# A change to a kernel

A Trainium2 kernel in raw Bass. Each change is traced through the code before it is run; then its result is given, and at the end why.

## The inputs

From the reference program:

~~~python
kernel_name = 'mk_conv_attn_hybrid_d4_conv_nhwc768_r4_7e69f8'
~~~

The reference program's inputs, by name, type and shape:

~~~text
x: float32 [8, 16, 16, 192]
L0_conv_qkv_w: float32 [192, 576]
L0_conv_qkv_b: float32 [576]
L0_conv_proj_w: float32 [192, 192]
L0_conv_proj_b: float32 [192]
L0_conv_rel_pos_h: float32 [27, 16]
L0_conv_rel_pos_w: float32 [27, 16]
L0_conv_norm1_w: float32 [192]
L0_conv_norm1_b: float32 [192]
L0_conv_norm2_w: float32 [192]
L0_conv_norm2_b: float32 [192]
L0_conv_fc1_w: float32 [192, 768]
L0_conv_fc1_b: float32 [768]
L0_conv_fc2_w: float32 [768, 192]
L0_conv_fc2_b: float32 [192]
L1_conv_w_qkv: float32 [192, 576]
L1_conv_b_qkv: float32 [576]
L1_conv_w_proj: float32 [192, 192]
L1_conv_b_proj: float32 [192]
L1_conv_rel_pos_h: float32 [63, 16]
L1_conv_rel_pos_w: float32 [63, 16]
L2_attn_W_kqv: float32 [192, 576]
L2_attn_b_kqv: float32 [576]
L2_attn_W_proj: float32 [192, 192]
L2_attn_b_proj: float32 [192]
L2_ffn_router_w: float32 [8, 192]
L2_ffn_w1: float32 [8, 512, 192]
L2_ffn_w2: float32 [8, 192, 512]
L3_attn_w_qkv: float32 [192, 576]
L3_attn_w_out: float32 [192, 192]
L3_attn_b_out: float32 [192]
L3_ffn_w_router: float32 [4, 192]
L3_ffn_gamma1: float32 [192]
L3_ffn_beta1: float32 [192]
L3_ffn_w1: float32 [1344, 192]
L3_ffn_b1: float32 [1344]
L3_ffn_w2: float32 [384, 960]
L3_ffn_b2: float32 [384]
~~~

## The kernel

This version passes the check below. Parts that the changes do not touch are left out, as marked.

~~~python
from contextlib import ExitStack
import numpy as np
import concourse.bass as bass
from concourse import mybir
F32 = mybir.dt.float32
BF16 = mybir.dt.bfloat16
ALU = mybir.AluOpType
ACT = mybir.ActivationFunctionType
AX = mybir.AxisListType
B, HH, WW, D = 8, 16, 16, 192
NTOK = HH * WW
HEADS, HD = 12, 16
QUADS, QH = 3, 4
IMGS = 2
TURNS = B // IMGS
T = IMGS * NTOK
TT = T // 128
# ... lines 18 to 20 left out
RR = 16
# ... lines 22 to 25 left out
MLP = 4 * D
NM = MLP // 128
E2, I2 = 8, 512
TILES = 2 * B * NTOK // 128 + E2 - 1
# ... lines 30 to 32 left out
FIRST = (2 * LATE * 128 - E2 * 127) // 128
REST = TILES - FIRST
SAFE = FIRST + 2 * TT + E2 - 1
# ... lines 36 to 42 left out
class Attn:
    def __init__(self, name, scale, rel=0, pad=False, causal=False, merge=False):
# ... lines 45 to 57 left out
        firsts += [[] for _ in range(len(seconds) - len(firsts))]
# ... lines 59 to 63 left out
        self.last = {b: max([u for u, c in self.front.items() if c == b], default=-1) for b in (0, 2)}
L0 = Attn("l0", HD ** -0.5, rel=WS, pad=True, merge=True)
L1 = Attn("l1", HD ** -0.5, rel=HH, merge=True)
L2 = Attn("l2", HD ** -0.5, causal=True, merge=True)
L3 = Attn("l3", D ** -0.5)
L4 = Attn("l4", HD ** -0.5)
LAYERS = L0, L1, L2, L3
# ... lines 71 to 86 stand in the diff
        self.sem = {n: ctx.enter_context(nc.semaphore(f"{loop}_{n}")) for n in names}
        self.per = {n: per.get(n, 1) for n in names}
        self.made = dict.fromkeys(names, 0)
class Port:
    def __init__(self, signals):
        self.s = signals
        self.seen = dict.fromkeys(signals.sem, 0)
# ... lines 94 to 96 left out
    def stage(self, turn, coming=None, rounds=0, looping=False):
        self.turn, self.coming, self.rounds, self.looping = turn, coming, rounds, looping
        self.starting = False
        self.seen["dve_step"] = 0
    def next(self, name, n=1):
        self.seen[name] += n
        return self.s.sem[name], self.rounds * self.s.per[name] + self.seen[name]
# ... lines 104 to 114 left out
    def adds(self, name):
        self.s.made[name] += self.looping
        return self.s.sem[name], 1
    def own(self, name):
        self.seen[name] += 1
        return self.s.sem[name], self.seen[name]
NAMES = ["dve_step", "var_ready", "rstd_ready", "gvar_ready", "grstd_ready", "rows_ready", "turned", "xt_ready",
# ... lines 122 to 126 left out
NAMES_B = ["dve_step", "pool_step", "var_ready", "rstd_ready", "rows_ready", "y_normed", "y_ready", "xg_ready", "turned", "xt_ready",
# ... lines 128 to 140 left out
def start_a(q, run, jobs):
    first, a1, a2, a3 = jobs
    for _ in first(q, 0):
        pass
    run(q, L0, 0, START_A, n=first(q, 1))
def round_a(q, run, jobs, more):
    first, a1, a2, a3 = jobs
    run(q, L0, 1, WITH_A1_L0, c=a1(q, 0))
    run(q, L1, 0, WITH_A1_L1, c=a1(q, 1))
    run(q, L1, 1, WITH_A2, c=a2(q, 0))
    run(q, L2, 0, WITH_A2, c=a2(q, 1))
    run(q, L2, 1, WITH_A3_L2, c=a3(q, 0), n=first(q, 0) if more else None)
    if more:
        run(q, L0, 0, WITH_A3_L0, c=a3(q, 1), n=first(q, 1))
def start_b(q, run, jobs, ahead=None):
    first, hidden, b1, b2 = jobs
    started = ahead or [first(q, im) for im in range(IMGS)]
    for _ in started[0]:
        pass
    for _ in range(FIRST_HOPS):
        next(started[1], None)
    run(q, L3, 0, PLAIN, n=started[1])
# ... lines 163 to 176 left out
    run(q, L3, 1, WITH_B1_NEXT, c=b1(q, 0), n=ahead[0])
    run(q, L4, 0, WITH_B1_HIDDEN, c=b1(q, 1), n=ahead[1], h=hidden(q, 0))
# ... lines 179 to 182 left out
        for _ in b2(q, 1):
# ... lines 184 to 199 left out
def program(nc, a, out, per):
    with ExitStack() as ctx:
        def sb(name, *shape, dt=F32):
            return ctx.enter_context(nc.sbuf_tensor(name, list(shape), dt))
        def sem(name):
            return ctx.enter_context(nc.semaphore(name))
# ... lines 206 to 245 left out
        gate = sb("gate", 128, IMGS, 2, E3)
        ones = sb("ones", 128, 128)
# ... lines 248 to 251 left out
        hid = zone[:, 0:NM * NTOK].rearrange("p (m t) -> p m t", m=NM)
        hids = [hid, relt[:, :, :, :].rearrange("p i s t -> p (i s) t")]
        z0 = NM * NTOK
# ... lines 255 to 279 left out
        q3, k3 = (lw[:, i * 1536:(i + 1) * 1536].rearrange("p (i s t) -> p i s t", i=IMGS, s=QUADS) for i in range(2))
        v3 = lw[:, 3072:4608].rearrange("p (i k h d) -> p i k h d", i=IMGS, k=2, h=HEADS)
# ... lines 282 to 300 left out
        both = sb("both", 128, ALL, E2)
# ... lines 302 to 308 left out
        table = sb("table", 1, 3, TILES, dt=mybir.dt.int32)
# ... lines 310 to 312 left out
        fc2 = sb("fc2", 128, NM, D)
        n2, n3 = 2 * MLP, 2 * MLP + NM * 2 * D
        ffn1 = rw[0:CH + 1, 0:n2].rearrange("p (c n) -> p c n", c=2)
        ffn2 = rw[:, n2:n3].rearrange("p (m f n) -> p m f n", m=NM, f=2)
        ffn2a = rw[0:CH + 1, n3:n3 + 4 * D].rearrange("p (c f n) -> p c f n", c=2, f=2)
        cols = sb("cols", CH + 1, 2, 4)
        gb3 = sb("gb3", 128, 2, D)
        ident = sb("ident", 128, 128)
# ... lines 321 to 334 stand in the diff
            "blank", "zeroed", "route_step", "chosen", "rank_mm", "rank_read", "placed", "scattered"))
        tabled, turned, xts_ready, up_mm, hds_ready, down_mm, y_ready, combined = (sem(n) for n in (
            "tabled", "turned", "xts_ready", "up_mm", "hds_ready", "down_mm", "y_ready",
            "combined"))
        w_in = [sem(f"w_in{i}") for i in range(4)]
        tile_in = [sem(f"tile_in{i}") for i in range(4)]
        tile_out = [sem(f"tile_out{i}") for i in range(4)]
        gathered = [[sem(f"gathered{i}{im}") for im in range(IMGS)] for i in range(2)]
        placed_rows = nc.dram_tensor("rows_by_expert", ((PLACES * E2 + E2 - 1) * 128, D), F32, kind="Internal").ap()
        sbb = Signals(nc, ctx, "b", NAMES_B, per.get("b", {}))
        def even(loads):
            parts = []
            for dst, src in loads:
                parts += [(dst[0:CH], src[0:CH]), (dst[CH:], src[CH:])] if dst.shape[0] == CH + 1 else [(dst, src)]
            return parts
        loads_qkv = even([(ident[:, :], a["ident"]), (cols[:, :, :], a["cols"]), (one16[:, :], a["one16"]), (wts["l0"], a["lw0"])])
        loads_rel = [(rw[:, 0:n0], a["relw0"]), (winrow[:, :], a["winrow"]), (es["l0"], a["es0"]), (epad[:, :], a["epad"]),
                     (kpad, a["kpad"]), (vpad[:, :, :], a["vpad"]), (tri[:, :], a["tri"])]
        loads_rest = even([(fc1[:, :, :], a["fc1"]), (fc2[:, :, :], a["fc2"]), (fc2b[:, :], a["fc2b"]),
# ... lines 354 to 365 left out
        def _(sp):
            tokens = a["x"].rearrange("(t p) d -> p t d", p=128)
            sp.dma_start(xall[:, 0:TT, :], tokens[:, 0:TT, :]).then_inc(ld_x, 16)
            for dst, src in loads_qkv:
                sp.dma_start(dst, src).then_inc(ld_qkv, 16)
            for dst, src in loads_rel:
                sp.dma_start(dst, src).then_inc(ld_rel, 16)
            for dst, src in loads_rest:
                sp.dma_start(dst, src).then_inc(ld_rest, 16)
            sp.dma_start(xall[:, TT:, :], tokens[:, TT:, :]).then_inc(ld_x_rest, 16)
            sp.wait_ge(blank, 1)
            for e in range(E2):
                rows = placed_rows[e * PLACES * 128:(e + 1) * PLACES * 128, :]
                sp.dma_start(rows.rearrange("(p n) d -> p (n d)", p=128), late[:, 0:PLACES * D]).then_inc(zeroed, 16)
            sp.dma_start(placed_rows[PLACES * E2 * 128:, :].rearrange("(p n) d -> p (n d)", p=128), late[:, 0:(E2 - 1) * D])\
                .then_inc(zeroed, 16)
            sp.wait_ge(sa.sem["proj_mm"], (TURNS - 1) * 3 * IMGS + 2 * IMGS)
            sp.dma_start(moe2[:, 0:EARLY * 4 * D], a["moe2"][:, 0:EARLY * 4 * D]).then_inc(ld_moe, 16)
            sp.wait_ge(sa.sem["v_mm"], TURNS * 3 * IMGS)
            sp.dma_start(moe2[:, EARLY * 4 * D:], a["moe2"][:, EARLY * 4 * D:]).then_inc(ld_moe, 16)
            sp.wait_ge(tabled, 1)
            sp.wait_ge(scattered, 16 * 2 * LATE)
            def fetch(k):
                if k >= 4:
                    sp.wait_ge(turned, k - 3)
                place = sp.value_load(table[0:1, 0, k:k + 1], min_val=0, max_val=(PLACES * E2 + E2 - 2) * 128)
                sp.dma_start(xin[k % 4], placed_rows[bass.ds(place, 128), :]).then_inc(tile_in[k % 4], 16)
                if k >= 4:
                    sp.wait_ge(up_mm, k - 3)
                row = sp.value_load(table[0:1, 2, k:k + 1], min_val=0, max_val=CH * (E2 - 1))
                sp.dma_start(moe1[:, k % 4, :, :], a["moe1"][bass.ds(row, CH), :, :]).then_inc(w_in[k % 4], 16)
            for k in range(FIRST):
                fetch(k)
            sp.wait_ge(tabled, 2)
            sp.wait_ge(scattered, 16 * 2 * ALL)
            for k in range(FIRST, TILES):
                fetch(k)
                if k == FIRST + 4:
# ... lines 404 to 409 stand in the diff
                sp.wait_ge(sbb.sem["turn_end"], (t + 1) * IMGS)
                sp.dma_start(out.rearrange("(t p) d -> p t d", p=128)[:, bass.ds(t * TT, TT), :],
                             turn_x(t)).then_inc(stored, 16)
            sp.wait_ge(stored, 16 * TURNS)
        @block.tensor
        def _(pe):
            def mm(o, w, m, start=True, stop=True):
                return pe.matmul(o, w, m, start=start, stop=stop)
            def fill(o):
                mm(o.rearrange("p (f k) -> p f k", f=2), ident[:, :], ident[:, :].unsqueeze(1).to_broadcast([128, 2, 128]))
            def paired(q, l, im):
# ... lines 421 to 423 left out
                def first_scores(u, at):
# ... lines 425 to 427 left out
                    for j in range(2):
                        r0 = 32 * (2 * (i % 2) + j)
                        r, rr = slice(r0, r0 + 32), slice(r0, r0 + 32)
                        if kind == "pads":
                            o = ps[:, b + j, 0:NPAD]
                            if at == 0:
                                last = mm(o, qb[r, im, s, 128:NTOK], kpad[r, s, :], True, False)
                            else:
                                last = mm(o, relt[rr, im, s, 128:NTOK], epad[rr, :], False, True)
# ... lines 437 to 444 left out
                        elif l.rel and at % 2:
                            last = mm(o, relt[rr, im, s, hs], es[l.name][rr, :], False, True)
                        else:
                            last = mm(o, qb[r, im, s, hs], kb[r, im, s, :], True, not l.rel)
                    return last
                def second_scores(u, at):
# ... lines 451 to 453 left out
                    for j in range(2):
# ... lines 455 to 457 left out
                        if kind == "pads":
                            ks = slice(half * BLOCK, (half + 1) * BLOCK)
                            o = ps[0:BLOCK, b + j, half * EDGE:(half + 1) * EDGE]
                            if at % 2 == 0:
                                last = mm(o, kpad[r, s, ks], qm[r, s, INNER:], True, False)
                            else:
                                last = mm(o, epad[rr, ks], relt[rr, im, s, INNER:], False, True)
# ... lines 465 to 470 left out
                        elif l.rel and at % 2:
                            last = mm(o, es[l.name][rr, hs], relt[rr, im, s, :], False, True)
                        else:
                            last = mm(o, kb[r, im, s, hs], qm[r, s, :], True, not l.rel)
                    return last
                def mask(b, front):
                    o = ps[:, b, :].rearrange("p (f k) -> p f k", f=2)[:, :, 0:128]
                    w, m = (ident16, tri16) if front else (tri16, ident16)
                    pe.matmul(o, w[:, :], m[:, :].unsqueeze(1).to_broadcast([128, 2, 128]), start=True, stop=False,
# ... lines 480 to 536 left out
                def warm():
                    if len(valued) < 2:
                        fill(ps[:, 4, NTOK:T])
                    elif len(valued) == 2:
                        fill(ps[:, 5, NTOK:T])
                    else:
                        fill(ps[:, 2, 0:NTOK])
                def piece(kind, k):
                    if kind == "S":
                        if k == 0:
                            if l.rel:
                                pe.wait_ge(*q.next("strips_ready"))
                            if l.pad:
                                pe.wait_ge(*q.next("packed"))
                                pe.wait_ge(const_ready, 1)
                            q.mark()
                        scores(k)
                    elif kind == "T":
# ... lines 555 to 572 left out
            def quad_b(l, xi, s, bank, at):
                for c in range(2):
                    last = mm(ps[:, bank, at:at + NTOK], wts[l.name][:, c, s * 128:(s + 1) * 128], xi[:, c, :],
                              c == 0, c == 1)
                return last
            def value_rows(l, xi, bank):
                for i in range(2):
                    for c in range(2):
                        last = mm(ps[:, bank, i * D:(i + 1) * D], xi[:, c, i * 128:(i + 1) * 128],
                                  wts[l.name][:, c, 768:768 + D], c == 0, c == 1)
                return last
            def qkv_a(q, l, im):
# ... lines 585 to 599 left out
                if l.rel:
# ... lines 601 to 604 left out
                    for half in range(2):
                        pe.wait_ge(*q.next("v_ready" if half else "k12_ready"))
                        fill(ps[:, 6 + half, 0:NTOK])
# ... lines 608 to 614 left out
                    for half in range(2):
                        pe.wait_ge(*q.next("rel_ready"))
                        fill(ps[:, 6 + half, 0:NTOK])
                        o = ps[:, 6 + half, 0:QUADS * 128].rearrange("p (s h w) -> p s h w", s=QUADS, h=HH)
                        for k in range(8):
                            at = 8 * half + k
                            last = pe.matmul(o[:, :, :, k], rwt[:, 1, at % l.rel, :], qi[:, :, :, at],
                                             start=k == 0, stop=True, skip_group_check=True)
                        last.then_inc(*q.adds("rel_mm"))
                        yield
# ... lines 625 to 630 stand in the diff
                    for i in range(2):
                        last = pe.transpose(ps[0:CH + 1, 6 + c, i * 128:(i + 1) * 128],
# ... lines 633 to 638 stand in the diff
            def project(q, l, im):
                for i in range(2):
                    t0 = im * NTOK + i * 128
                    for c in range(2):
                        last = mm(ps[:, 6, i * D:(i + 1) * D], xt[:, c, t0:t0 + 128], wp[:, LAYERS.index(l), c, :],
# ... lines 644 to 646 left out
            def ranks(t0, t1, n):
                pe.wait_ge(chosen, n)
                o = ps[:, 7, NTOK:NTOK + (t1 - t0) * E2]
                last = mm(o, prior[:, :], both[:, t0:t1, :].rearrange("p i e -> p (i e)"), True, False)
                for t in range(t0, t1 - 1):
                    w = (t1 - t - 1) * E2
                    last = mm(ps[:, 7, NTOK + (t + 1 - t0) * E2:NTOK + (t1 - t0) * E2].rearrange(
                        "p (i e) -> p i e", e=E2), ones[:, :],
                        both[:, t, :].unsqueeze(1).to_broadcast([128, t1 - t - 1, E2]), False, t0 == 0 and t == t1 - 2)
                if t0:
                    mm(o.rearrange("p (i e) -> p i e", e=E2), ones[:, :],
                       count[:, 0, :].unsqueeze(1).to_broadcast([128, t1 - t0, E2]), False, True)
                    mm(ps[:, 7, 400:400 + E2], ones[:, :], imp[:, :])
                    last = mm(ps[:, 7, 384:384 + E2], ones[:, :], count[:, 2, :])
                else:
                    last = mm(ps[:, 7, 384:384 + 2 * E2], ones[:, :], count[:, 0:2, :].rearrange("p n e -> p (n e)"))
                last.then_inc(rank_mm, 1)
            def normed(q):
                yield
                yield
                pe.wait_ge(*q.next("rows_ready"))
            def gate_logits(q, w, im):
                n = w.shape[2]
                pe.wait_ge(*q.next("xt_ready"))
                for i in range(2):
                    t0 = im * NTOK + i * 128
                    for c in range(2):
                        last = mm(ps[:, 6, i * n:(i + 1) * n], xt[0:CH, c, t0:t0 + 128], w[:, c, :], c == 0, c == 1)
                last.then_inc(*q.adds("gate_mm"))
                yield
            def chain_a1(q, im):
# ... lines 678 to 685 left out
                for k, bank in enumerate((6, 7, 6)):
                    if k == 2:
                        pe.wait_ge(*q.next("h_ready"))
                    for m in (2 * k, 2 * k + 1):
                        for c in range(2):
                            last = mm(ps[:, bank, m % 2 * NTOK:(m % 2 + 1) * NTOK], fc1[:, c, m * 128:(m + 1) * 128],
                                      xi[:, c, :], c == 0, c == 1)
                    last.then_inc(*q.adds("fc1_mm"))
                    yield
# ... lines 695 to 705 stand in the diff
                pe.wait_ge(*q.next("rows_ready"))
                flip(q, x, im)
                yield
                pe.wait_ge(*q.next("stat_ready"))
                mm(ps[0:CH, 6, NTOK:NTOK + 2], ggrp[:, :], gst[:, 0, :]).then_inc(*q.adds("stat_mm"))
                yield
                pe.wait_ge(*q.next("stat_ready"))
                mm(ps[0:CH, 6, NTOK + 2:NTOK + 4], ggrp[:, :], gst[:, 1, :]).then_inc(*q.adds("stat_mm"))
                q.passed("stat_ready", 1)
                routed = q.turn == TURNS - 1 and im == 0
# ... lines 716 to 732 left out
            def chain_a3(q, im):
# ... lines 734 to 736 left out
                flip(q, xl[:, q.turn * TT:(q.turn + 1) * TT, :], im)
                yield
                yield from gate_logits(q, rout[:, :, 0:E2], im)
                pe.wait_ge(*q.next("gate_in"))
                yield
            def first_b(q, im):
# ... lines 743 to 748 stand in the diff
                        at = c * NTOK + i * 128
                        last = pe.transpose(ps[0:CH + 1, t_bank, at:at + 128], xn[:, 2 * im + i, c * CH:c * CH + CH + 1],
# ... lines 751 to 760 stand in the diff
                quad_b(L3, xp, 2, q2k0_bank, 0)
                quad_b(L3, xp, 3, q2k0_bank, NTOK).then_inc(*q.adds("n_q2k0_mm"))
                yield
                if not im:
# ... lines 765 to 777 left out
            def hidden_b(q, im):
                xi = xt[:, :, im * NTOK:(im + 1) * NTOK]
                for k, bank in enumerate((2, 3, 2)):
                    if k == 2:
                        pe.wait_ge(*q.next("h_ready"))
                    for m in (2 * k, 2 * k + 1):
                        for c in range(2):
                            last = mm(ps[:, bank, m % 2 * NTOK:(m % 2 + 1) * NTOK], ffn1[:, c, m * 128:(m + 1) * 128],
# ... lines 786 to 807 left out
            def chain_b1(q, im):
                yield from back(q, im, "after qkv" if im else "side_free")
                yield from project(q, L3, im)
                pe.wait_ge(*q.next("rows_ready"))
# ... lines 812 to 816 left out
                for e in range(E3):
                    for half in range(2):
                        at = (e % 2) * NTOK + half * 128
                        last = pe.transpose(ps[:, 6 + e // 2, at:at + 128],
                                            p4[:, half, e:e + 1].to_broadcast([128, 128]), ident[:, :])
# ... lines 822 to 826 left out
                for half in range(2):
                    for e in range(E3):
                        for k in range(3):
                            last = mm(ps[:, 6, half * E3 + e:half * E3 + e + 1], ahead[:, e, 2 * k + half, :],
# ... lines 831 to 866 left out
            pe.wait_ge(ld_qkv, 16 * len(loads_qkv))
            pe.wait_ge(set_up, 1)
# ... lines 869 to 882 left out
            def turn(k):
# ... lines 884 to 901 left out
            def down(k):
# ... lines 903 to 909 left out
                last.then_inc(down_mm, 1)
# ... lines 911 to 916 left out
            def tile(k):
                if k + 2 < TILES:
                    turn(k + 2)
                if k + 1 < TILES:
                    up(k + 1)
                if k == FIRST:
                    pe.wait_ge(tabled, 2)
                down(k)
# ... lines 925 to 930 left out
            pe.wait_ge(ffn2_summed, 1)
# ... lines 932 to 937 left out
        def _(act):
            def paired(q, l):
                n = len(l.units)
                def exponents(b):
# ... lines 942 to 948 left out
                    if kind == "pads":
                        dst = pkp[:, i % 4].rearrange("p j k q -> p j (k q)")
                        src = ps[0:BLOCK, c:c + 2, 0:2 * EDGE]
                    elif l.causal:
                        dst = pk[:, i % 4].rearrange("p j k q -> p j (k q)")[:, :, 0:NTOK + 128]
                        src = ps[:, c:c + 2, 0:NTOK + 128]
                    else:
                        dst = pk[:, i % 4].rearrange("p j k q -> p (j k q)")
                        src = ps[:, c:c + 2, :].rearrange("p b k -> p (b k)")
                    act.activation(dst, src, ACT.Exp).then_inc(*q.adds("exp_done"))
# ... lines 959 to 990 left out
            def qkv_a(q, l, im):
                act.wait_ge(*q.next("q01_mm"))
                dst = qn[:, :, :] if l.pad else qt[:, im]
# ... lines 994 to 1074 left out
            def first_b(q, im):
# ... lines 1076 to 1090 left out
                keys(L3, k3[:, im, 0, :], ps[:, q2k0_bank, NTOK:T]).then_inc(*q.adds("n_q2k0_ready"))
# ... lines 1092 to 1109 left out
            def chain_b1(q, im):
# ... lines 1111 to 1117 left out
                for _ in range(3):
# ... lines 1119 to 1130 left out
            def chain_b2(q, im):
# ... lines 1132 to 1134 left out
                for _ in range(4):
                    yield
            act.wait_ge(ld_qkv, 16 * len(loads_qkv))
            act.wait_ge(set_up, 1)
            jobs = first_a, chain_a1, chain_a2, chain_a3
            q = Port(sa)
# ... lines 1141 to 1154 left out
            def tile(k):
                act.wait_ge(up_mm, k + 1)
                if k >= 3:
                    act.wait_ge(down_mm, k - 2)
                act.activation(hds[:, k % 3, :, :].rearrange("p m t -> p (m t)"), ps[:, 2 + k % 2, :], ACT.Silu)\
                    .then_inc(hds_ready, 1)
                if k >= 2:
                    keep(k - 2)
            tiles(TILE_ORDER, begin, tile, c=chain_a3(q, 1), r=None, n=None)
            keep(TILES - 2)
            keep(TILES - 1)
            act.wait_ge(set_b, 1)
# ... lines 1167 to 1175 left out
        def _(pool):
# ... lines 1177 to 1182 left out
            def gather(turn, images=range(IMGS)):
                if turn >= 2:
                    pool.wait_ge(combined, IMGS * (turn - 1))
                    pool.wait_ge(sbb.sem["choice_mm"], 2 * IMGS * (turn - 1))
                for im in images:
# ... lines 1188 to 1194 stand in the diff
                                    .then_inc(gathered[turn % 2][im], 16)
            def rstd_b(q, part, im):
                i2 = slice(2 * im, 2 * im + 2)
                pool.wait_ge(*q.next(("var_ready", "n_var")[part]))
                pool.tensor_tensor(rstds2[:, part, i2], ves[:, part, i2], nhalf[:, 0:2], ALU.pow)\
                    .then_inc(*q.adds(("rstd_ready", "n_rstd")[part]))
            def chain_b1(q, im):
                rstd_b(q, 0, im)
                rstd_b(q, 0, im)
                i2 = slice(2 * im, 2 * im + 2)
                g3 = gb3[:, :, :].unsqueeze(2).to_broadcast([128, 2, 2, D])
                pool.wait_ge(*q.next("y_normed"))
# ... lines 1207 to 1212 stand in the diff
            def pack(q, im):
                pool.wait_ge(*q.next("q01_ready"))
                pool.wait_ge(*q.next("q2k0_ready"))
                pool.sem_inc(*q.adds("waited"))
                for z, packed in by_window(qn[:, :, :], qt[:, im, :, :]):
                    ins = pool.tensor_copy(packed, z)
                ins.then_inc(*q.adds("packed"))
# ... lines 1220 to 1225 stand in the diff
                    if not more and im == 0:
                        pool.wait_ge(sa.sem["pv_mm"], QUADS * (6 * (TURNS - 1) + 2))
                        scatter(0, 2, 1)
                    elif not more:
                        scatter(4, 6, 1)
                for im in range(IMGS):
# ... lines 1232 to 1234 left out
                for name in ("q01_ready", "q2k0_ready"):
                    q.passed(name, 2 * IMGS)
                for im in range(IMGS):
# ... lines 1238 to 1242 left out
            pool.wait_ge(set_up, 1)
            q = Port(sa)
            for im in range(IMGS):
# ... lines 1246 to 1253 left out
            for n, landed in enumerate(tile_out):
                pool.wait_ge(landed, 16 * len(range(n, SAFE, 4)))
            q = Port(sbb)
            for im in range(IMGS):
                gather(0, [im])
                rstd_b(q, 1, im)
            pool.wait_ge(set_b, 1)
            for n, landed in enumerate(tile_out):
                pool.wait_ge(landed, 16 * len(range(n, TILES, 4)))
            gather(1)
            for t in range(TURNS - 1):
                q.stage(t, t + 1)
                for im in range(IMGS):
# ... lines 1267 to 1271 left out
            for im in range(IMGS):
                chain_b1(q, im)
        @block.vector
        def _(dve):
            def norm(q, tiles, src, dst, eps, signal=None):
# ... lines 1277 to 1288 left out
                for i in tiles:
                    dve.tensor_scalar(dst[:, i, 0:D], src[:, i, 0:D], mv[:, i, 0:1], rstd[:, i:i + 1],
                                      ALU.subtract, ALU.mult)
                    ins = dve.tensor_scalar(dst[:, i, D:D + 64], src[:, i, 128:D], mv[:, i, 0:1], rstd[:, i:i + 1],
# ... lines 1293 to 1311 left out
            def position_sums(q, l, im):
                if l.pad and q.starting and im == 0:
# ... lines 1314 to 1316 left out
                    dve.tensor_scalar(kpad, kpad, L0.scale, one16[:, 0:1], ALU.mult, ALU.add).then_inc(const_ready, 1)
                def put(z, at, n, w):
                    dst = relt[:, im, :, at:at + n * w].rearrange("p s (h w) -> p s h w", h=n)
# ... lines 1320 to 1365 left out
            def paired(q, l, im):
# ... lines 1367 to 1395 left out
                def piece(kind, k):
# ... lines 1397 to 1401 left out
                    elif kind == "T":
# ... lines 1403 to 1409 left out
            def residual(q, name, bank, im):
                dve.wait_ge(*q.next(name))
                dst = x[:, 2 * im:2 * im + 2, 0:D]
                return dve.tensor_tensor(dst, ps[:, bank, 0:2 * D].rearrange("p (i d) -> p i d", i=2), dst, ALU.add)
            def first_residual(q, im):
                dve.wait_ge(*q.next("proj_mm"))
                dve.tensor_tensor(x[:, 2 * im:2 * im + 2, 0:D], ps[:, 6, 0:2 * D].rearrange("p (i d) -> p i d", i=2),
                                  image_x(q.turn, im), ALU.add).then_inc(*q.adds("dve_step"))
                dve.wait_ge(*q.own("dve_step"))
            def probabilities(q, n, im):
# ... lines 1420 to 1424 left out
                dve.tensor_tensor(gl[:, i2, 0:n], lg, gm[:, i2].unsqueeze(2).to_broadcast([128, 2, n]),
# ... lines 1426 to 1431 left out
                return gs[:, i2].unsqueeze(2).to_broadcast([128, 2, n])
# ... lines 1433 to 1444 left out
            def query_key(l, query, key, bank):
                dve.tensor_copy(query, bank[:, 0:NTOK])
                return dve.tensor_scalar(key, bank[:, NTOK:T], l.scale, one16[:, 0:1], ALU.mult, ALU.add)
            def normalise(q, part, im, src, dst, to=None):
                dve.wait_ge(*q.next(("rstd_ready", "n_rstd")[part]))
                to = im if to is None else to
                for i in range(2):
                    k = 2 * im + i
                    ins = dve.tensor_scalar(dst[:, 2 * to + i, 0:D], src[:, k, 0:D], mvs[:, part, k, 0:1],
# ... lines 1454 to 1469 left out
            def chain_a1(q, im):
# ... lines 1471 to 1478 left out
                normalise(q, 0, im, x, xn).then_inc(*q.adds("rows_ready"))
                yield
                dve.wait_ge(*q.next("turned"))
                keep_xt1(im, 2).then_inc(*q.adds("xt1_ready"))
                choosing = choose(0, LATE, 1) if q.turn == TURNS - 1 and im == 0 else iter(())
                next(choosing, None)
                yield
# ... lines 1486 to 1491 stand in the diff
                for c in range(2):
                    ins = dve.bn_stats(stats[0:CH, c, :], ps[0:CH, 6 + c, 0:NTOK])
                ins.then_inc(*q.adds("dve_step"))
                dve.wait_ge(*q.own("dve_step"))
# ... lines 1496 to 1511 left out
                routed = q.turn == TURNS - 1 and im == 0
# ... lines 1513 to 1527 left out
            def later_norm(q, im, keep):
# ... lines 1529 to 1531 left out
                if keep:
                    dve.tensor_copy(image_x(q.turn, im), x[:, 2 * im:2 * im + 2, 0:D])
                moments(q, 0, im, x, 1e-5)
                yield
                normalise(q, 0, im, x, kept(q) if keep else xn).then_inc(*q.adds("rows_ready"))
            def kept(q):
                if q.turn == 0:
                    dve.wait_ge(zeroed, 16 * (E2 + 1))
                return xl[:, q.turn * TT:(q.turn + 1) * TT, :]
# ... lines 1541 to 1545 left out
            def choose(t0, t1, n):
                w = t1 - t0
                p, z, top = pall[:, t0:t1, :], left[:, t0:t1, :], peak[:, t0:t1]
                wide = top.unsqueeze(2).to_broadcast([128, w, E2])
                rating = order[:, :].unsqueeze(1).to_broadcast([128, w, E2])
# ... lines 1551 to 1682 left out
            def first_b(q, im):
                dve.sem_inc(*q.adds("waited"))
                dve.wait_ge(gathered[q.coming % 2][im], 16 * 4 * (q.coming // 2 + 1))
                for k in range(2):
# ... lines 1687 to 1692 left out
                    dve.wait_ge(*((q.own("dve_step") if k == 0 else (combined, IMGS * q.coming + im + 1))))
# ... lines 1694 to 1711 left out
            def chain_b1(q, im):
# ... lines 1713 to 1718 left out
                normalise(q, 0, im, x, lx).then_inc(*q.adds("rows_ready"))
                dve.wait_ge(*q.next("rows_ready"))
# ... lines 1721 to 1814 left out
            dve.memset(v[:, :, :, :, HD:VW], 1.0).then_inc(set_up, 1)
            dve.wait_ge(ld_qkv, 16 * len(loads_qkv))
# ... lines 1817 to 1822 left out
            for t in range(TURNS - 1):
                q.stage(t, t + 1)
                dve.sem_clear(q.s.sem["dve_step"])
                round_a(q, run, jobs, True)
            q.stage(TURNS - 1)
            dve.sem_clear(q.s.sem["dve_step"])
            round_a(q, run, jobs, False)
            def route():
                dve.wait_ge(sa.sem["turn_end"], TURNS * IMGS)
# ... lines 1832 to 1864 left out
            def tile(k):
                if k + 2 < TILES:
                    turned_in(k + 2)
                dve.wait_ge(down_mm, k + 1)
                if k >= 4:
                    dve.wait_ge(tile_out[k % 4], 16 * (k // 4))
                dve.tensor_copy(yst[:, k % 4, :], ps[:, 4 + k % 2, 0:D]).then_inc(y_ready, 1)
# ... lines 1872 to 1884 left out
            dve.memset(gl[:, :, :], 0.0).then_inc(set_b, 1)
            dve.wait_ge(set_b, 1)
# ... lines 1887 to 1894 left out
            dve.tensor_tensor(ffn2a[:, :, 0, :], ffn2a[:, :, 0, :], ffn2a[:, :, 1, :], ALU.add)\
                .then_inc(ffn2_summed, 1)
            for t in range(TURNS - 1):
                q.stage(t, t + 1)
                dve.sem_clear(q.s.sem["dve_step"])
                round_b(q, run, jobs, True)
            q.stage(TURNS - 1)
            dve.sem_clear(q.s.sem["dve_step"])
            round_b(q, run, jobs, False)
        return {"a": sa.made, "b": sbb.made}
def attention_weights(w, b):
    o = np.zeros((CH + 1, 2, WL), np.float32)
    qk = o[:, :, 0:2 * QUADS * 128].reshape(CH + 1, 2, 2, HEADS, 32)
    for c in range(2):
        rows = slice(c * CH, (c + 1) * CH)
        qk[0:CH, c, :, :, 0:HD] = w[rows, 0:2 * D].reshape(CH, 2, HEADS, HD)
        o[0:CH, c, 768:] = w[rows, 2 * D:3 * D]
    if b is not None:
        qk[CH, 1, :, :, 0:HD] = b[0:2 * D].reshape(2, HEADS, HD)
        o[CH, 1, 768:] = b[2 * D:3 * D]
    return o
def by_chunk(w, b=None):
    o = np.zeros((CH + (b is not None), 2, w.shape[1]), np.float32)
    o[0:CH] = w.reshape(2, CH, -1).transpose(1, 0, 2)
# ... lines 1919 to 1921 left out
def rel_weights(rh, rw, n):
    o = np.zeros((QH, 32, 2, n, QH, 2, RR), np.float32)
    idx = np.arange(n)[:, None] - np.arange(n)[None, :] + n - 1
# ... lines 1925 to 1927 left out
    return o.reshape(128, -1)
def strips(z):
    return np.tile(z.reshape(2 * RR, -1), (QH, 1)).astype(np.float32)
def constants():
    h, w = np.divmod(np.arange(NTOK), WW)
    window = (h // WS) * 2 + w // WS
    t = np.arange(NTOK)
    grid = t.reshape(HH, WW)
    packed = np.concatenate([grid[0:WS, 0:WS].ravel(), grid[0:WS, WS:].ravel(), grid[WS:].ravel()])
    e1, e0 = np.zeros((2, 2, RR, NTOK), np.float32)
    e1[0, h, t] = e1[1, w, t] = 1
    e0[0, h[packed] % WS, t] = e0[1, w[packed] % WS, t] = 1
    a, b = np.divmod(np.arange(NPAD), WS)
    epad = np.zeros((2, RR, NPAD), np.float32)
    epad[0, a, np.arange(NPAD)] = epad[1, b, np.arange(NPAD)] = 1
    winrow = np.zeros((2, RR, NTOK), np.float32)
    for n in range(4):
# ... lines 1945 to 1948 left out
        winrow[row] = np.where(window[packed] == n, MASKED, 0)
    i = np.arange(128)
    c = np.arange(CH) // 6
    one16 = (i % 32 == HD).astype(np.float32).reshape(128, 1)
    all_ones = np.ones((128, 128))
    ties = np.stack([np.hstack([i[:, None] < i[None, :], all_ones]),
                     np.hstack([all_ones, i[:, None] > i[None, :]])], 1).astype(np.float32)
    return {"es0": strips(e0), "es1": strips(e1), "epad": strips(epad), "winrow": strips(winrow),
            "one16": one16, "ties": ties, "tri": np.where(i[None, :] > i[:, None], MASKED, 0).astype(np.float32),
            "ident": np.eye(128, dtype=np.float32),
            "slot0": np.broadcast_to(np.arange(E2) * (PLACES * 128), (128, E2)).astype(np.float32),
            "prior": (i[:128, None] < i[None, :128]).astype(np.float32),
            "steps0": np.concatenate([np.arange(PLACES + 1) * 128, np.tri(E2).reshape(-1), np.tri(2 * E2).reshape(-1),
                                      np.arange(REST), [1] * (E2 - 1) + [1 - E2] + [1] * (E2 - 1) + [0],
                                      np.arange(2 * E2) % E2 * PLACES]).astype(np.float32)[None],
            "ggrp": np.where(c[:, None] == c[None, :], 1 / 6, 0).astype(np.float32)}
def kernel(**inputs):
    import concourse.bacc as bacc
    from concourse.bass_utils import run_bass_kernel_spmd as run
    i = {n: np.asarray(z) for n, z in inputs.items()}
    a = constants()
    a["x"] = i["x"].reshape(B * NTOK, D)
    l0 = attention_weights(i["L0_conv_qkv_w"], i["L0_conv_qkv_b"])
    l1 = attention_weights(i["L1_conv_w_qkv"], i["L1_conv_b_qkv"])
    perm = np.r_[D:2 * D, 0:D, 2 * D:3 * D]
    l2 = attention_weights(i["L2_attn_W_kqv"][:, perm], i["L2_attn_b_kqv"][perm])
    l3 = attention_weights(i["L3_attn_w_qkv"], None)
    a["wp"] = np.stack([by_chunk(i[w], i[b]) for w, b in (("L0_conv_proj_w", "L0_conv_proj_b"),
# ... lines 1977 to 1979 left out
    w1t = i["L3_ffn_w1"].T
    l4 = attention_weights(w1t[:, MLP:], i["L3_ffn_b1"][MLP:])
    a["lw0"], a["lw1"], a["lw2"] = l0, l1, l2
    a["lwb"] = np.stack([l3, l4], 1)
    a["relw0"] = rel_weights(i["L0_conv_rel_pos_h"], i["L0_conv_rel_pos_w"], WS)
# ... lines 1985 to 1991 stand in the diff
        cols[0:CH, :, n] = i["L0_conv_" + name].reshape(2, CH).T
    a["cols"] = cols
    kpad = np.zeros((QUADS, QH, 32, NPAD), np.float32)
    kpad[:, :, 0:HD, :] = i["L0_conv_qkv_b"][D:2 * D].reshape(QUADS, QH, HD, 1)
    a["kpad"] = kpad.reshape(QUADS, 128, NPAD).transpose(1, 0, 2)
    vpad = np.ones((98, HEADS, VW), np.float32)
    vpad[:, :, 0:HD] = i["L0_conv_qkv_b"][2 * D:].reshape(1, HEADS, HD)
    a["vpad"] = vpad
    a["rout"] = np.concatenate([by_chunk(i["L2_ffn_router_w"].T), by_chunk(i["L3_ffn_w_router"].T)], 2)
    a["moe1"] = i["L2_ffn_w1"].transpose(0, 2, 1).reshape(E2, 2, CH, I2).transpose(0, 2, 1, 3).reshape(E2 * CH, 2, I2)
    a["moe2"] = i["L2_ffn_w2"].transpose(0, 2, 1).reshape(E2, 4, 128, D).transpose(2, 0, 1, 3).reshape(128, E2 * 4 * D)
    a["ffn1"] = by_chunk(w1t[:, 0:MLP], i["L3_ffn_b1"][0:MLP])
    w2t = i["L3_ffn_w2"].T.reshape(MLP + D, 2, D)
    a["ffn2"] = w2t[0:MLP].reshape(MLP // 128, 128, 2, D).transpose(1, 0, 2, 3)
    a["ffn2a"] = by_chunk(w2t[MLP:].reshape(D, 2 * D), i["L3_ffn_b2"]).reshape(CH + 1, 2, 2, D)
    a["gb3"] = np.broadcast_to(np.stack([i["L3_ffn_gamma1"], i["L3_ffn_beta1"]])[None], (128, 2, D))
    a = {n: np.ascontiguousarray(z) for n, z in a.items()}
    per = {}
    for _ in range(2):
# ... lines 2011 to 2015 left out
    return r.results[0]["out"].reshape(B, HH, WW, D)
~~~

## The check

Each version is built for the chip and then run in the instruction-level simulator with its race detector on. The run must end, and the outputs must be finite and agree with the reference within bounds. A version can fail by a data race, a semaphore race, a deadlock, NaN or inf, wrong values, a read of memory that it has not written, or a refusal by the build. The simulator fills memory that was never written with NaN and refuses most reads of bytes that still belong to an earlier tile. The race detector takes semaphore waits and drains, with what follows from them, as order. Queue order serves between TensorE's matmuls and transposes, except in the row-tile case below; on another engine it does not order a compute instruction's write after an earlier compute instruction's read, whatever the distance. It also counts as data races, when nothing orders them, two engines on one PSUM bank and 32-partition quadrant, reads included; two matmuls from different row tiles of one tiling mode into one bank and quadrant; and two Pool instructions in which different Q7 cores both read or both write the same 16 partitions, the cores being counted from each operand's start partition. A wait on an engine's compute instruction covers its earlier compute instructions. Most reads of SBUF or PSUM bytes last written under another tensor's name are refused, padding included.

## Change 1, to the kernel above

~~~diff
--- before.py
+++ after.py
@@ -71,16 +71,17 @@
 PAIRS = 6
 START_A = "SnSnSnTnSnSnSnTSnSVSnSTSnSVSnV"
 WITH_A1_L0 = "ScScScWTcScScScWTcScScVcScScTWcScScSVccVccccc"
-WITH_A1_L1 = "ScScTWScTWcScWWSVccTccScccScVcWcVWWcccccccc"
-WITH_A2 = "ScScTWScTWWcScWWSVWcTWcScScVcV"
-WITH_A3_L2 = "ScScTWScTWWcScnWSVWcTWcnScnSnVnVnnnnnn"
+WITH_A1_L1 = "ScScTWScTWcScWSVccTccScccScVcWcVWcccccccc"
+WITH_A2 = "ScScTWScTWcScWSVWcTWcScScVcV"
+WITH_A3_L2 = "ScScTWScTWcScnWSVWcTWcnScnSnVnVnnnnnn"
 WITH_A3_L0 = "ScScScWTcnScnWScSccnTWSnSnVnSnSnTnSnSSVnV"
-PLAIN = "SnSnTSnSTSSVTSSVSV"
-WITH_B1_NEXT = "nSncSncTSncnWWnScWTScSVTcSncSVScnVcnWcc"
-WITH_B1_HIDDEN = "nScnhSchTSchWWhScWTScSVTcSncWSVScnVcnWcc"
+PLAIN = "SnSnWTSnWSWTSWSVTSWSVSWV"
+WITH_B1_NEXT = "nSncSncTSncnWnScWTScSVTcSncSVScnVcnWcc"
+WITH_B1_HIDDEN = "nScnhSchTSchWhScWTScSVTcSncWSVScnVcnWcc"
 WITH_B2_HIDDEN = "SchShTShcWhScTScSVTScSVScV"
 WITH_B2_NEXT = "ScnSnTSncWnScTScSVTScSVScV"
 FIRST_HOPS = 6
+ROWS_A = 8
 TILE_ORDER = "ccPcMcMcMcMcMcM" + "rM" * 7 + "M" * (TILES - 15) + "nnMM"
 class Signals:
     def __init__(self, nc, ctx, loop, names, per):
@@ -321,14 +322,14 @@
         vpad = sb("vpad", 98, HEADS, VW)
         winrow = sb("winrow", 128, NTOK)
         tri = sb("tri", 128, 128)
-        fc2b = sb("fc2b", 1, D)
+        fc2b = sb("fc2b", 128, D)
         ggrp = sb("ggrp", CH, CH)
         rout = sb("rout", CH, 2, E2 + E3)
         ps = ctx.enter_context(nc.psum_tensor("ps", [128, 8, 512], F32))
         ld_x, ld_x_rest, ld_qkv, ld_rel, ld_rest, ld_b, ld_moe, ld_late, ld_ffn = (
             sem(n) for n in ("ld_x", "ld_x_rest", "ld_qkv", "ld_rel", "ld_rest", "ld_b", "ld_moe", "ld_late",
                           "ld_ffn"))
-        set_up, const_ready, set_b, ffn2_summed = sem("set_up"), sem("const_ready"), sem("set_b"), sem("ffn2_summed")
+        biased, set_up, const_ready, set_b, ffn2_summed = sem("biased"), sem("set_up"), sem("const_ready"), sem("set_b"), sem("ffn2_summed")
         stored = sem("stored")
         sa = Signals(nc, ctx, "a", NAMES, per.get("a", {}))
         blank, zeroed, route_step, chosen, rank_mm, rank_read, placed, scattered = (sem(n) for n in (
@@ -404,6 +405,7 @@
                     for dst, src in loads_b:
                         sp.dma_start(dst, src).then_inc(ld_b, 16)
             sp.wait_ge(down_mm, TILES)
+            sp.wait_ge(gathered[0][IMGS - 1], 16 * 4)
             for dst, src in loads_ffn:
                 sp.dma_start(dst, src).then_inc(ld_ffn, 16)
             with sp.Fori(0, TURNS) as t:
@@ -625,6 +627,10 @@
             def first_a(q, im):
                 yield
                 yield
+                if q.starting and not im:
+                    pe.wait_ge(ld_qkv, 16 * len(loads_qkv))
+                    for _ in range(3):
+                        fill(ps[:, 4, NTOK:T])
                 pe.wait_ge(*q.next("n_rows"))
                 rows_in = 2 * (1 - im)
                 for c in range(2):
@@ -633,6 +639,9 @@
                                             xn[:, rows_in + i, c * CH:c * CH + CH + 1], ident[:, :])
                 last.then_inc(*q.adds("n_turned"))
                 yield
+                if q.starting and not im:
+                    for _ in range(4):
+                        fill(ps[:, 4, NTOK:T])
                 pe.wait_ge(*q.next("n_xt0"))
                 pe.wait_ge(*q.next("n_xt1"))
                 yield from qkv_a(q, L0, im)
@@ -695,11 +704,10 @@
                 pe.wait_ge(*q.next("h_ready"))
                 for i in range(2):
                     o = ps[:, 7, i * D:(i + 1) * D]
-                    mm(o, ones[0:1, :], fc2b[:, :], True, False)
                     for m in range(NM):
                         if i == 0 and m == 4:
                             pe.wait_ge(*q.next("h_ready"))
-                        last = mm(o, hid[:, m, i * 128:(i + 1) * 128], fc2[:, m, :], False, m == NM - 1)
+                        last = mm(o, hid[:, m, i * 128:(i + 1) * 128], fc2[:, m, :], m == 0, m == NM - 1)
                     if i:
                         last.then_inc(*q.adds("fc2_mm"))
                     yield
@@ -743,6 +751,9 @@
                 t_bank, q01_bank, q2k0_bank, k12_bank, v_bank = (0, 1, 2, 3, 2) if im else (2, 3, 2, 0, 1)
                 yield
                 yield
+                if q.starting and im:
+                    for _ in range(4):
+                        fill(ps[:, 4, NTOK:T])
                 pe.wait_ge(*q.next("n_rows"))
                 for c in range(2):
                     for i in range(2):
@@ -751,10 +762,15 @@
                                             ident[:, :])
                 last.then_inc(*q.adds("n_turned"))
                 yield
+                if q.starting:
+                    for _ in range(2):
+                        fill(ps[:, 4, NTOK:T])
                 pe.wait_ge(*q.next("n_xt"))
                 quad_b(L3, xp, 0, q01_bank, 0)
                 quad_b(L3, xp, 1, q01_bank, NTOK).then_inc(*q.adds("n_q01_mm"))
                 yield
+                if q.starting and im:
+                    fill(ps[:, 4, NTOK:T])
                 if im:
                     pe.wait_ge(*q.next("n_q01_ready"))
                     yield
@@ -1188,7 +1204,7 @@
                     for i in (2 * im, 2 * im + 1):
                         for k in range(2):
                             if turn == 0:
-                                pool.wait_ge(down_mm, min(SAFE + 2 + 2 * i + k, TILES))
+                                pool.wait_ge(down_mm, min(SAFE + 2 + i + k, TILES))
                             pool.indirect_dma_start(
                                 gy[:, turn % 2, k, i, :], None, placed_rows[:, :],
                                 bass.IndirectOffsetOnAxis(slot[:, k, turn * TT + i:turn * TT + i + 1], 0))\
@@ -1207,6 +1223,10 @@
                 pool.tensor_tensor(yb[:, i2, :], yb[:, i2, :], g3[:, 0], ALU.mult).then_inc(*q.adds("pool_step"))
                 pool.wait_ge(*q.next("pool_step"))
                 pool.tensor_tensor(yb[:, i2, :], yb[:, i2, :], g3[:, 1], ALU.add).then_inc(*q.adds("y_ready"))
+            def add_bias(q, im):
+                dst = x[:, 2 * im:2 * im + 2, 0:D]
+                pool.wait_ge(sa.sem["rows_ready"], ROWS_A * q.turn + 2 * im + 1)
+                pool.tensor_tensor(dst, dst, fc2b[:, :].unsqueeze(1).to_broadcast([128, 2, D]), ALU.add).then_inc(biased, 1)
             def rstd_groups(q):
                 pool.wait_ge(*q.next("gvar_ready"))
                 pool.tensor_tensor(rstd[:, :], ve[:, :], nhalf[:, :], ALU.pow).then_inc(*q.adds("grstd_ready"))
@@ -1220,6 +1240,7 @@
             def round_a(q, more):
                 for im in range(IMGS):
                     rstd_b(q, 0, im)
+                    add_bias(q, im)
                     if not more and im == 1:
                         scatter(2, 4, 1)
                     rstd_groups(q)
@@ -1486,6 +1507,7 @@
                 for _ in range(4):
                     next(choosing, None)
                     yield
+                dve.wait_ge(biased, IMGS * q.turn + im + 1)
                 residual(q, "fc2_mm", 7, im).then_inc(*q.adds("rows_ready"))
                 yield
                 dve.wait_ge(*q.next("turned"))
@@ -1985,7 +2007,7 @@
     a["relw1"] = rel_weights(i["L1_conv_rel_pos_h"], i["L1_conv_rel_pos_w"], HH)
     a["fc1"] = by_chunk(i["L0_conv_fc1_w"], i["L0_conv_fc1_b"])
     a["fc2"] = i["L0_conv_fc2_w"].reshape(MLP // 128, 128, D).transpose(1, 0, 2)
-    a["fc2b"] = i["L0_conv_fc2_b"].reshape(1, D)
+    a["fc2b"] = np.tile(i["L0_conv_fc2_b"].reshape(1, D), (128, 1))
     cols = np.zeros((CH + 1, 2, 4), np.float32)
     cols[CH, :, 0::2] = 1
     for n, name in enumerate(("norm1_w", "norm1_b", "norm2_w", "norm2_b")):
~~~

### Trace

1. Hunks in diff order.
- Schedule strings: `W` removed from WITH_A1_L1, WITH_A2, WITH_A3_L2, WITH_B1_NEXT and WITH_B1_HIDDEN; six `W` added to PLAIN; `ROWS_A = 8`. Banks 4 and 5, and after a third V bank 2, through `warm`.
- `fc2b` becomes [128, D]; new semaphore `biased`.
- SP waits `gathered[0][1] >= 64` before `loads_ffn`.
- PE `first_a`: a wait on `ld_qkv`, 3 fills, then 4 fills, bank 4.
- PE fc2: the `ones` by `fc2b` matmul goes; start moves to `m == 0`, bank 7.
- PE `first_b`: fills in bank 4 while `q.starting`.
- Pool gather of turn 0: the `down_mm` threshold has `i + k` in place of `2 * i + k`.
- Pool `add_bias`, called in `round_a`; DVE waits `biased` before the fc2 residual.
- Host: `fc2b` tiled to 128 rows.

2. Strings. PLAIN without `W` is SnSnTSnSTSSVTSSVSV, the old string: nine S, three n, three T, three V, same order. WITH_A1_L1 loses one W in `ScWWSV` and one in `VWW`; the eight trailing c remain. WITH_A2, WITH_A3_L2, WITH_B1_NEXT and WITH_B1_HIDDEN lose only W. PE's `warm` issues only a matmul, without a semaphore, so no count moves.

3. Can the new W in PLAIN disturb bank 4 or 5? At zero or one V the fill is `ps[:, 4, NTOK:T]`, and at two V it is `ps[:, 5, NTOK:T]`. The last is the W in `SVSWV`. A fill starts a new group and, by the Trainium skill's page on PSUM, clears bits of the bank but not data, so a finished V result in other columns stays. The V lines are left out. The branches of `warm` fit results of the first two V in bank 4 and of the third in bank 5; then bank 5 is free of this run's readers at that W. WITH_A1_L1 has a W at two V and WITH_B1_HIDDEN one at one V, with the same banks. No printed line shows a conflict, though the assignment for L3 is inferred.

4. `fc2b`: who writes all 128 rows, and does Pool know? `loads_rest` copies `a["fc2b"]`, now 128 by 192, into `fc2b[:, :]`. `even` splits only shapes of 97 rows, so one DMA serves. Pool has no direct wait on `ld_rest` in the printed part. The chain is: `project` reads `wp`, which appears in neither `loads_qkv` nor `loads_rel` (both printed whole), so it most plausibly sits in `loads_rest`. PE must then have waited for that group before the first `proj_mm`. DVE waits `proj_mm` in `first_residual`, then raises `rows_ready`, on which Pool waits. The order is transitive. PE also reads fc1 and fc2 from the group, but later. Space: a one-partition tensor already reserves its bytes on every partition, so nothing grows.

5. `rows_ready` thresholds. Pool waits `ROWS_A * q.turn + 2 * im + 1`. In `chain_a1` an image raises it twice: at `normalise(q, 0, im, x, xn)` and at `residual(q, "fc2_mm", 7, im)`. `later_norm` raises it once, serving the a2 and a3 stages. That gives 4 per image and 8 per turn. The round order is a1(0), a1(1), a2(0), a2(1), a3(0), a3(1). Turn 0: image 0's normalise is 1, its residual 2, image 1's normalise 3. Turn 3: 25 and 27. The formula gives 1, 3, 25, 27. Part of the a2 chain is left out, so 8 is not fully proven, but PE's printed waits agree. Only `dve_step` is cleared, so the count runs on.

6. Is x safe under `add_bias`? DVE's first residual writes x and its normalise reads x; the increment is on the last normalise instruction, and a wait on it covers the earlier ones. Pool then updates only `x[:, 2*im:2*im+2, 0:D]`. DVE's next access to that image is the residual, after `biased >= 2*turn + im + 1`. Pool adds once per image in order: 1, 2, 3, up to 8. PE flips x only after the second `rows_ready`. The other image has different columns. Both operands are fp32 in SBUF from partition 0, shapes [128, 2, 192], legal on Pool. The result is x + b + fc2, as before.

7. Can Pool and DVE wait in a ring? Pool does `rstd_b`, giving `rstd_ready`; DVE normalises and raises `rows_ready`; Pool adds; `rstd_groups` then waits `gvar_ready`, which DVE reaches after the residual. DVE's choose steps before the `biased` wait need nothing that Pool issues after `add_bias` in the printed lines; the scatter comes later for image 1. No ring.

8. fc2 matmuls. For i = 0, m = 0 starts, m = 5 stops; for i = 1 the same at columns 192 to 383. The second start clears bits when the first group is complete, as the old `ones` matmul also did. `hid` for m below 4 follows the `h_ready` wait before the loop, and m = 4 still waits for the last. Yields are unchanged.

9. SP wait. Image 1 of turn 0 issues two i by two k, four DMAs, hence 64, the full count. `gathered[0][1]` grows again only at turn 2, whose gather needs `combined` and `choice_mm >= 4`. PE reaches that work after `ffn2_summed`, which needs these ffn loads, so no other increment can meet the wait. Ring? Pool issues image 1 after `rstd_b(q, 1, 0)`, needing `n_var` from DVE's `first_b`, which waits `gathered[0][0]`. The ffn sum sits after the starting part on DVE; the intervening lines are left out, yet nothing printed has `first_b` read ffn data.

10. Gather thresholds. Image 0 now reaches SAFE+4 at most instead of SAFE+5, image 1 SAFE+6 instead of SAFE+8. Is data protected by them? The rows come from `tile_out` waits over `range(n, SAFE, 4)` before the gather, which are unchanged. The first threshold, SAFE+2, is unchanged too, so the gathers already overlapped later tiles. Lower thresholds cannot deadlock.

11. `first_a` fills. `ident` is in `loads_qkv`, and PE waits for it. Bank 4 has no earlier reader at the start. `stage` sets `starting` False, so later rounds skip them.

12. `first_b` fills. Image 1: hop 3 has four fills, hop 4 two, hop 5 one, all inside `FIRST_HOPS = 6`, ahead of PLAIN. Image 0: two fills after the transposes. The last tile is 38, and DVE reads `ps[:, 4 + 38 % 2, 0:D]`, bank 4. Is that read finished before the image 0 fills? PE's hop 3 waits `n_rows`, which DVE could have raised in the two n hops before the last two M. What covers it otherwise is PE's left-out stretch before `ffn2_summed`; ACT and Pool both wait `set_b` there, raised by DVE after its tiles, and PE's `set_up` wait in the first phase suggests the same. That line is not visible.

13. Forecast: counts, bias placement and ordering close on printed lines. The riskiest new access with a visible close is Pool's write of x, closed by `dve.wait_ge(biased, IMGS * q.turn + im + 1)`. The remaining doubt is the bank 4 fill at the start of the second phase, which would be a data race if PE lacks that wait. A pass is more likely.

Verdict before the run: it passes the check (chance of passing: 70 in 100).

### Result

The version failed with a data race.

~~~text
PsumBankConflict: PSUM bank conflict (core 0): PE WRITE(ps) and the earlier DVE READ(ps) both use PSUM bank 4, partitions 0-31, and nothing orders them: the earlier instruction is DVE instruction #1170 and engine PE is only synchronized with DVE instructions through #1168.
Prior Instruction I-17124 : DVE TensorCopy wait:S[tile_out2]>=144 out=[dt.float32@zone_set+896:[[4248, 128], [1, 192]]] in=[dt.float32@ps_set+2048:[[4096, 128], [1, 192]]]  update:S[y_ready]++1
Current Instruction I-9589 :  PE Matmult out=[dt.float32@ps_set+2304:[[4096, 128], [1, 256]]] in=[dt.float32@ident_set:[[128, 128], [0, 2], [1, 128]], dt.float32@ident_set:[[128, 128], [1, 128]]] start_tensor_calc=True stop_tensor_calc=True tile_size=(128, 128) tile_position=(0, 0) 
~~~

## Trying a fix

Step 12 found it: PE's `fill(ps[:, 4, NTOK:T])` in `first_b` meets DVE #1170, the copy of tile 38 (144 = 16 * 9 on `tile_out2`), while PE knows DVE only through #1168. `y_ready` at `TILES`, waited before image 0's fills, orders all later ones.

~~~diff
--- before.py
+++ after.py
@@ -764,4 +764,5 @@
                 yield
                 if q.starting:
+                    pe.wait_ge(y_ready, TILES)
                     for _ in range(2):
                         fill(ps[:, 4, NTOK:T])
~~~

DVE raises `y_ready` once per tile, so 39 means that the copies of tiles 37 and 38 are done, and both banks are free. Those copies precede DVE's third hop of `first_b` and need nothing that PE issues after this wait, so no ring is expected. Image 1's fills come after image 0 is exhausted. The remaining risk is a later fault in the second phase, such as a new `W` in `PLAIN` against left-out readers. Chance of passing: 84 in 100.

The patched version passed the check.

The pass confirms that the wait orders PE's new fills after the copy of tile 38; it was not run on a chip. It cures the fault and keeps all of the change, giving up at most the overlap of image 0's two fills, and of what PE issues after them, with the last copies. That the copies precede DVE's third hop rests partly on left-out code. The run does not prove the shorter gather thresholds or the SP wait on their own.

## Why change 1 failed

The rule of the check and of the Trainium skill's PSUM page is by bank and quadrant: two engines overlapping there raise `PSUM_COLLISION`, disjoint columns included, and readers mostly get wrong data. A chip would be harmed if the two overlapped in time (not run). Before the change, `first_b` wrote only banks 0 to 3, so nothing of it met the tiles' copies out of bank 4.

The trace in hindsight. Step 12 reached the right pair and then let it go. It took it as likely that PE is held by `set_b` because ACT and Pool are. The printed `set_b` waits belong to ACT, Pool and DVE. PE's `set_up` wait belongs to the first phase, so it says nothing about this one, and `ffn2_summed` is raised on DVE after the starting part, as step 9 itself held.

The printed code showed the danger: `nnMM` puts two hops before the last copies, so `n_rows` need not cover them, and the older matmuls of `first_b` gave no reason for an order on bank 4. Step 13 then ranked an open question below a guess. The patched version names the copies directly through `y_ready`.

Step 10's SAFE+8 for image 1 holds only if the `min` with `TILES` cuts the old threshold there: the sum reaches SAFE + 2 + 6 + 1 = SAFE + 9, and the line that sets `LATE`, on which SAFE depends, is left out. This does not alter its finding.

To carry over. When warm-up matmuls are added at a phase boundary, find the last access, read or write, by another engine to the bank and quadrants they write, and name the PE wait that covers that exact instruction, directly or through another engine; disjoint columns, or waits that only other engines make, do not count.
